# A change to a kernel

A Trainium2 kernel in raw Bass. Each change is traced through the code before it is run; then its result is given, and at the end why.

## The inputs

From the reference program:

~~~python
kernel_name = 'mk_adj_resnorm_d1_adj_r2_269e8a'
_drawn_inputs = setup_inputs
def setup_inputs(seed: int=0):
    np.random.seed(seed)
    _w = jnp.asarray
    def _rec_inputs():
        import jax
        import jax.numpy as jnp
        _gk = jax.random.key(seed)
        x = -9.806e-05 + 1 * jax.random.normal(jax.random.fold_in(_gk, 1), (8192, 128), jnp.float32)
        _a = jax.random.bernoulli(jax.random.fold_in(_gk, 2), 0.000976562, (8192, 8192))
        _a = jnp.logical_or(_a, jnp.swapaxes(_a, -1, -2))
        _a = jnp.logical_or(_a, jnp.eye(8192, dtype=bool))
        _af = _a.astype(jnp.float32)
        adj = _af
        return (x, adj)
    x, adj = _rec_inputs()
    def _L0_gnn_setup():
        import jax, jax.numpy as jnp
        import numpy as np
        N, F_IN, HEADS, F_OUT = (2048, 128, 4, 32)
        DENSITY = 0.05
        key = jax.random.key(seed)
        k_x, k_adj, k_w, k_as, k_ad, k_b = jax.random.split(key, 6)
        x = jax.random.normal(k_x, (N, F_IN), dtype=jnp.float32)
        adj = (jax.random.uniform(k_adj, (N, N)) < DENSITY).astype(jnp.float32)
        adj = jnp.maximum(adj, jnp.eye(N, dtype=jnp.float32))
        weight = jax.random.normal(k_w, (HEADS * F_OUT, F_IN), dtype=jnp.float32) * 0.1
        att_src = jax.random.normal(k_as, (1, HEADS, F_OUT), dtype=jnp.float32) * 0.1
        att_dst = jax.random.normal(k_ad, (1, HEADS, F_OUT), dtype=jnp.float32) * 0.1
        bias = jax.random.normal(k_b, (HEADS * F_OUT,), dtype=jnp.float32) * 0.1
        return {'x': x, 'adj_matrix': adj, 'weight': weight, 'att_src': att_src, 'att_dst': att_dst, 'bias': bias}
    _L0_gnn_all = _L0_gnn_setup()
    _L0_gnn_in = {k: v for k, v in _L0_gnn_all.items() if k in ('weight', 'att_src', 'att_dst', 'bias')}
    del _L0_gnn_all
    return {'x': x, 'adj': adj, 'L0_gnn_weight': _L0_gnn_in['weight'], 'L0_gnn_att_src': _L0_gnn_in['att_src'], 'L0_gnn_att_dst': _L0_gnn_in['att_dst'], 'L0_gnn_bias': _L0_gnn_in['bias']}
def setup_inputs(seed=0):
    import zlib
    import numpy as np
    out = dict(_drawn_inputs(seed))
    spreads = {}
    factors = {}
    for name, (base, spread) in spreads.items():
        noise = np.random.default_rng([zlib.crc32(name.encode()), seed]).standard_normal(out[name].shape)
        drawn = base * np.exp(spread * noise) if base else spread * noise
        out[name] = jnp.asarray(drawn.astype(out[name].dtype))
    for name, factor in factors.items():
        out[name] = (out[name] * factor).astype(out[name].dtype)
    return out
~~~

## The kernel

This version passes the check below.

~~~python
from contextlib import ExitStack
import concourse.bass as bass
from concourse import mybir
P = 128
F32 = mybir.dt.float32
FP16 = mybir.dt.float16
FP8 = mybir.dt.float8e4
U16 = mybir.dt.uint16
ALU = mybir.AluOpType
ACT = mybir.ActivationFunctionType
AX_X = mybir.AxisListType.X
EPS = 1e-5
SLOPE = 0.2
LO = 2.0 ** 11
HI_SCALE = 2.0 ** 8
STEEP = 2.0 ** 64
def gat_kernel(nc, x, xT, adj, weight, weightT, att_src, att_dst, bias, out):
    N, F = x.shape
    H, FO = att_src.shape[1], att_src.shape[2]
    assert F == P and H * FO == P and H == 4
    NT = N // P
    G = 4
    NG = NT // G
    MB = 4
    MC = MB * P
    NCH = N // MC
    W = FO + 1
    VA = 4 * W
    VQ = 2 * W
    RING = 4
    UNIT = 2
    AU = 4
    UPC = NG // UNIT
    SPLIT = 2
    EXTRA = (1, 3, 6, 9, 12, 14)
    XB = 8
    NXB = NT // XB
    NQ = 4
    QT = NT // NQ
    GPQ = NG // NQ
    assert QT * H * W == MB * H * VA
    scratch = nc.dram_tensor("dst_scores_dram", (NT, H, P), F32, kind="Internal").ap()
    with ExitStack() as ctx:
        def sb(name, shape, dt):
            return ctx.enter_context(nc.sbuf_tensor(name, shape, dt))
        def sem(name):
            return ctx.enter_context(nc.semaphore(name))
        passed = {name: sem(f"passed_{name}") for name in ("act", "dve", "pe")}
        psum = ctx.enter_context(nc.psum_tensor("psum", [P, 2 * MB, 512], F32))
        vals_am_raw = sb("vals_am", [P, NT * H * VA // 2], F32)
        vals_am = vals_am_raw[:].bitcast(FP16).rearrange("p (t h w) -> p t h w", t=NT, h=H)
        xt_sb = vals_am_raw[:, 0:N]
        vals_a = sb("vals_a", [P, NT, H, VQ], FP16)
        masks_raw = sb("masks_raw", [P, RING * H * G * MC // 4], F32)
        masks = masks_raw[:].bitcast(FP8).rearrange("p (r h t m) -> p r h t m", r=RING, h=H, t=G)
        masks16 = masks_raw[:].bitcast(U16).rearrange("p (r h x) -> p r h x", r=RING, h=H)
        feat = masks_raw[:].rearrange("p (t h f) -> p t h f", t=NT, h=H)
        adj8 = sb("adj8", [P, AU, UNIT, G, MC], FP8)
        adj16 = adj8[:].rearrange("p a u t m -> p a u (t m)").bitcast(U16)
        drow = sb("drow", [P, 2, MB, H, P], F32)
        x_res = sb("x_res", [P, 2, MB, F], F32)
        stage_raw = sb("stage_raw", [P, MB * H * VA], F32)
        parts = stage_raw[:].rearrange("p (g s k w) -> p g s k w", g=MB * H, s=2, k=2)
        q_tmp = sb("q_tmp", [P, QT * H * W], F32)
        comb = q_tmp[:, 0:MB * H * VA // 2]
        tot = q_tmp[:, MB * H * VA // 2:MB * H * (VA // 2 + W)].rearrange(
            "p (x w) -> p x w", w=W)
        y = sb("y", [P, MB, F], F32)
        y_out = sb("y_out", [P, MB, F], F32)
        w_nat = sb("w_nat", [P, F], F32)
        w_ext = sb("w_ext", [P, F + 2 * H], F32)
        att_col = sb("att_col", [P, 2], F32)
        head_rows = sb("head_rows", [P, H], F32)
        att_diag = sb("att_diag", [P, 2, H], F32)
        bias_b = sb("bias_b", [P, F], F32)
        ident = sb("ident", [P, P], F32)
        s_col = sb("s_col", [P, NT, H], F32)
        d_col = sb("d_col", [P, NT, H], F32)
        d_tr = sb("d_tr", [P, 2, P], F32)
        s_max1 = sb("s_max1", [P, H], F32)
        s_max = sb("s_max", [P, H], F32)
        s_neg = sb("s_neg", [P, NT, H], F32)
        s_steep = sb("s_steep", [P, NT, H], F32)
        s_shift = sb("s_shift", [P, NT, H], F32)
        d_shift = sb("d_shift", [P, NT, H], F32)
        p_exp = sb("p_exp", [P, NT, H], F32)
        q_exp = sb("q_exp", [P, NT, H], F32)
        ab_arg = sb("ab_arg", [P, NT, H, 2], F32)
        ab = sb("ab", [P, NT, H, 2, 2], F32)
        den_inv = sb("den_inv", [P, MB * H, 1], F32)
        bn = sb("bn", [P, MB, 6], F32)
        mv = sb("mv", [P, MB, 2], F32)
        rstd = sb("rstd", [P, MB, 1], F32)
        half = sb("half", [P, MB, 1], F32)
        params_loaded = sem("params_loaded")
        att_loaded = sem("att_loaded")
        att_ready = sem("att_ready")
        xt_loaded = [sem(f"xt_loaded{i}") for i in range(NXB)]
        ident_zeroed = sem("ident_zeroed")
        ident_ready = sem("ident_ready")
        bias_loaded = sem("bias_loaded")
        att_proj = sem("att_proj")
        w_ext_ready = sem("w_ext_ready")
        projected = sem("projected")
        feat_copied = sem("feat_copied")
        scores_copied = sem("scores_copied")
        d_transposed = sem("d_transposed")
        d_tr_ready = sem("d_tr_ready")
        d_stored = sem("d_stored")
        dve_step = sem("dve_step")
        max1_ready = sem("max1_ready")
        max_ready = sem("max_ready")
        exp_args = sem("exp_args")
        exps_ready = sem("exps_ready")
        exps_scaled = sem("exps_scaled")
        p_products = sem("p_products")
        q_products = sem("q_products")
        his_ready = sem("his_ready")
        los_ready = sem("los_ready")
        vals_ready = sem("vals_ready")
        drow_loaded = [sem(f"drow_loaded{i}") for i in range(2)]
        xres_loaded = [sem(f"xres_loaded{i}") for i in range(2)]
        adj_loaded = [sem(f"adj_loaded{i}") for i in range(AU)]
        slot_free = sem("slot_free")
        act_masks = sem("act_masks")
        dve_masks = sem("dve_masks")
        masks_ready = sem("masks_ready")
        block_done = sem("block_done")
        block_free = sem("block_free")
        pool_step = sem("pool_step")
        den_ready = sem("den_ready")
        den_inverted = sem("den_inverted")
        y_ready = sem("y_ready")
        var_ready = sem("var_ready")
        rstd_ready = sem("rstd_ready")
        bn_done = sem("bn_done")
        mv_ready = sem("mv_ready")
        out_ready = sem("out_ready")
        out_stored = sem("out_stored")
        xT_b = xT.rearrange("f (b n) -> b f n", b=NXB)
        adj_u = adj.rearrange("(u t p) m -> u p t m", u=UPC, t=UNIT * G)
        x_c = x.rearrange("(c j p) f -> c p j f", c=NCH, j=MB)
        out_c = out.rearrange("(c j p) f -> c p j f", c=NCH, j=MB)
        drow_c = scratch.rearrange("(c j) h p -> c (j h p)", c=NCH)
        def times_head_factor(engine, tmp, h, e, tiles, done):
            ev = e[:, tiles].rearrange("p t h -> p (t h)").unsqueeze(2)
            tv = tmp[:].rearrange("p (x w) -> p x w", w=W)
            engine.tensor_tensor(tv[:, :, 0:FO], h[:, tiles].rearrange("p t h f -> p (t h) f"),
                                 ev.to_broadcast([P, QT * H, FO]), ALU.mult).then_inc(done, 1)
            engine.tensor_copy(tv[:, :, FO:W], ev).then_inc(done, 1)
        block = ctx.enter_context(nc.Block())
        @block.sync
        def _(sp):
            for k, att in enumerate((att_src, att_dst)):
                sp.dma_start(att_col[:, k:k + 1], att.rearrange("a h f -> (h f) a")).then_inc(att_loaded, 16)
            sp.dma_start(w_nat[:], weight).then_inc(params_loaded, 16)
            sp.dma_start(w_ext[:, 0:F], weightT).then_inc(params_loaded, 16)
            for b in range(NXB):
                sp.dma_start(xt_sb[:, b * XB * P:(b + 1) * XB * P], xT_b[b]).then_inc(xt_loaded[b], 16)
            sp.dma_start(bias_b[:], bias.rearrange("(a f) -> a f", a=1).to_broadcast([P, F])).then_inc(
                bias_loaded, 16)
            sp.wait_ge(d_tr_ready, 1)
            sp.dma_start(scratch.rearrange("(k t) h p -> (t h) k p", k=2), d_tr[:]).then_inc(d_stored, 16)
            sp.wait_ge(d_stored, 16)
            def load_scores(c, k):
                sp.dma_start(drow[:, k].rearrange("p j h m -> p (j h m)"),
                             drow_c[bass.ds(c, 1), :].to_broadcast([P, MB * H * P])).then_inc(drow_loaded[k], 16)
            def load_x(c, k):
                sp.dma_start(x_res[:, k], x_c[bass.ds(c, 1)].rearrange("a p j f -> p (a j) f")).then_inc(
                    xres_loaded[k], 16)
            def store_chunk(c):
                sp.wait_ge(out_ready, c + 1)
                sp.dma_start(out_c[bass.ds(c, 1)].rearrange("a p j f -> p (a j) f"), y_out[:]).then_inc(
                    out_stored, 16)
            for k in range(2):
                load_scores(k, k)
                load_x(k, k)
            with sp.Fori(0, NCH // 2 - 1) as i:
                for k in range(2):
                    sp.wait_ge(act_masks, NG * (2 * i + k + 1))
                    sp.wait_ge(dve_masks, NG * (2 * i + k + 1))
                    load_scores(2 * i + k + 2, k)
                    store_chunk(2 * i + k)
                    load_x(2 * i + k + 2, k)
            store_chunk(NCH - 2)
            store_chunk(NCH - 1)
            sp.wait_ge(out_stored, 16 * NCH)
        @block.gpsimd
        def _(pool):
            nc.gpsimd.memset(ident[:], 0.0).then_inc(ident_zeroed, 1)
            pool.wait_ge(ident_zeroed, 1)
            nc.gpsimd.affine_select(out=ident[:], in_=ident[:], compare_op=ALU.not_equal, fill=1.0, base=0,
                                    pattern=[[-1, P]], channel_multiplier=1).then_inc(ident_ready, 1)
            nc.gpsimd.memset(half[:], -0.5).then_inc(pool_step, 1)
            def load_adj(u):
                if u >= AU:
                    pool.wait_ge(slot_free, RING + UNIT * (u - AU + 1))
                pool.dma_start(adj8[:, u % AU].rearrange("p u t m -> p (u t) m"),
                               adj_u[u % UPC][:, :, (u // UPC) * MC:(u // UPC + 1) * MC]).then_inc(
                                   adj_loaded[u % AU], 16)
            STEPS = 6
            def combine(c):
                n = 1 + STEPS * c
                pool.wait_ge(block_free, MB * (c + 2))
                sums = stage_raw[:].rearrange("p (x w) -> p x w", w=W)
                abv = ab[:, c * MB:(c + 1) * MB].rearrange("p j h s k -> p (j h s k)").unsqueeze(2)
                nc.gpsimd.tensor_tensor(sums, sums, abv.to_broadcast([P, 4 * MB * H, W]), ALU.mult).then_inc(
                    pool_step, 1)
                pool.wait_ge(pool_step, n + 1)
                hl = stage_raw[:].rearrange("p (x k w) -> p x k w", k=2, w=W)
                nc.gpsimd.tensor_tensor(comb.rearrange("p (x w) -> p x w", w=W), hl[:, :, 0], hl[:, :, 1],
                                        ALU.add).then_inc(pool_step, 1)
                pool.wait_ge(pool_step, n + 2)
            def total(c):
                c2 = comb.rearrange("p (x s w) -> p x s w", s=2, w=W)
                nc.gpsimd.tensor_tensor(tot, c2[:, :, 0], c2[:, :, 1], ALU.add).then_inc(den_ready, 1)
            def residual(c):
                n = 3 + STEPS * c
                k = c % 2
                pool.wait_ge(xres_loaded[k], 16 * (c // 2 + 1))
                xv = x_res[:, k]
                nc.gpsimd.tensor_tensor(xv, xv, bias_b[:].unsqueeze(1).to_broadcast([P, MB, F]), ALU.add).then_inc(
                    pool_step, 1)
                pool.wait_ge(den_inverted, c + 1)
                yv = y[:].rearrange("p j (h f) -> p (j h) f", h=H)
                nc.gpsimd.tensor_tensor(yv, tot[:, :, 0:FO], den_inv[:].to_broadcast([P, MB * H, FO]),
                                        ALU.mult).then_inc(pool_step, 1)
                pool.wait_ge(pool_step, n + 2)
                nc.gpsimd.tensor_tensor(y[:], y[:], xv, ALU.add).then_inc(y_ready, 1)
            def inverse_std(c, n):
                pool.wait_ge(mv_ready, c + 1)
                nc.gpsimd.tensor_scalar(rstd[:], mv[:, :, 1:2], EPS, None, ALU.add).then_inc(pool_step, 1)
                pool.wait_ge(pool_step, n + 1)
                nc.gpsimd.tensor_tensor(rstd[:], rstd[:], half[:], ALU.pow).then_inc(rstd_ready, 1)
            def normalise(c):
                n = 6 + STEPS * c
                inverse_std(c, n - 1)
                nc.gpsimd.tensor_tensor(y[:], y[:], mv[:, :, 0:1].to_broadcast([P, MB, F]), ALU.subtract).then_inc(
                    pool_step, 1)
                pool.wait_ge(pool_step, n + 1)
                pool.wait_ge(rstd_ready, c + 1)
                if c:
                    pool.wait_ge(out_stored, 16 * c)
                nc.gpsimd.tensor_tensor(y_out[:], y[:], rstd[:].to_broadcast([P, MB, F]), ALU.mult).then_inc(
                    out_ready, 1)
            def chunk(c):
                for u in range(UPC):
                    if c or u >= AU:
                        load_adj(c * UPC + u)
                    if c and u == 3:
                        combine(c - 1)
                        total(c - 1)
                    if c and u == 4:
                        residual(c - 1)
                    if c and u == 6:
                        normalise(c - 1)
            for u in range(AU):
                load_adj(u)
            pool.wait_ge(max1_ready, 1)
            nc.gpsimd.partition_all_reduce(s_max[:], s_max1[:], P, bass.bass_isa.ReduceOp.max).then_inc(max_ready, 1)
            for q in range(NQ):
                tiles = slice(q * QT, (q + 1) * QT)
                if q == 0:
                    pool.wait_ge(exps_scaled, 1)
                    pool.wait_ge(feat_copied, NXB)
                else:
                    pool.wait_ge(his_ready, 2 * q)
                    pool.wait_ge(los_ready, 2 * q)
                times_head_factor(nc.gpsimd, q_tmp, feat, q_exp, tiles, q_products)
            pool.wait_ge(bias_loaded, 16)
            for c in range(NCH):
                chunk(c)
            inverse_std(NCH - 1, 1 + STEPS * (NCH - 1))
        @block.scalar
        def _(act):
            for b in range(NXB):
                act.wait_ge(projected, b + 1)
                src = psum[:, MB * (b % 2):MB * (b % 2 + 1), 0:2 * (F + 2 * H)].rearrange(
                    "p a (t f) -> p a t f", t=2)[:, :, :, 0:F]
                dst = feat[:, b * XB:(b + 1) * XB].rearrange("p (a t) h f -> p a t (h f)", t=2)
                nc.scalar.activation(dst, src, ACT.Copy).then_inc(feat_copied, 1)
            act.wait_ge(exp_args, 1)
            nc.scalar.activation(p_exp[:], s_shift[:], ACT.Exp)
            nc.scalar.activation(q_exp[:], s_shift[:], ACT.Exp, scale=SLOPE)
            nc.scalar.activation(ab[:, :, :, :, 0], ab_arg[:], ACT.Exp).then_inc(exps_ready, 1)
            def high_parts(q):
                va = vals_am[:, q * QT:(q + 1) * QT].rearrange("p t h w -> p (t h) w")
                vq = vals_a[:, q * QT:(q + 1) * QT].rearrange("p t h w -> p (t h) w")
                pt = stage_raw[:].rearrange("p (x w) -> p x w", w=W)
                qt = q_tmp[:].rearrange("p (x w) -> p x w", w=W)
                act.wait_ge(p_products, 2 * (q + 1))
                nc.scalar.activation(va[:, :, 0:W], pt, ACT.Copy, scale=1.0 / LO).then_inc(his_ready, 1)
                act.wait_ge(q_products, 2 * (q + 1))
                nc.scalar.activation(va[:, :, 2 * W:3 * W], qt, ACT.Copy, scale=-1.0 / LO)
                nc.scalar.activation(vq[:, :, 0:W], qt, ACT.Copy, scale=1.0 / LO).then_inc(his_ready, 1)
            def negated_low(q):
                va = vals_am[:, q * QT:(q + 1) * QT].rearrange("p t h w -> p (t h) w")
                vq = vals_a[:, q * QT:(q + 1) * QT].rearrange("p t h w -> p (t h) w")
                act.wait_ge(los_ready, 2 * (q + 1))
                nc.scalar.activation(va[:, :, 3 * W:4 * W], vq[:, :, W:2 * W], ACT.Copy, scale=-1.0).then_inc(
                    vals_ready, 1)
            def compare(c, k, g):
                act.wait_ge(slot_free, NG * c + g + 1)
                act.sem_inc(passed["act"], 1)
                heads = [(h, t) for h in range(SPLIT) for t in range(G)] + [(SPLIT, 0)] * (g in EXTRA)
                for h, t in heads:
                    n = g * G + t
                    last = nc.scalar.activation(
                        masks[:, g % RING, h, t, :].rearrange("p (j m) -> p j m", j=MB), drow[:, k, :, h, :],
                        ACT.Sigmoid, scale=STEEP, bias=s_steep[:, n, h:h + 1], saturate=False)
                last.then_inc(act_masks, 1)
            def copy_out(c, first=False):
                for j in range(MB):
                    if j < MB - 1:
                        act.wait_ge(block_done, (MB - 1) * c + j + 1)
                    else:
                        act.wait_ge(slot_free, RING + NG * (c + 1))
                    if j == 0 and not first:
                        act.wait_ge(den_ready, c)
                    nc.scalar.activation(
                        stage_raw[:, j * H * VA:(j + 1) * H * VA].rearrange("p (a w) -> p a w", a=2),
                        psum[:, 2 * j:2 * j + 2, 0:2 * VA], ACT.Copy).then_inc(block_free, 1)
            def chunk(c, k, loads, tail):
                act.wait_ge(drow_loaded[k], 16 * loads)
                for g in range(NG):
                    compare(c, k, g)
                    if g == 2 and tail:
                        copy_out(c - 1, first=tail == "first")
            high_parts(0)
            act.wait_ge(drow_loaded[0], 16)
            for g in range(NG):
                if g < NQ:
                    compare(0, 0, g)
                    negated_low(g)
                    if g + 1 < NQ:
                        high_parts(g + 1)
                else:
                    compare(0, 0, g)
            chunk(1, 1, 1, "first")
            with act.Fori(1, NCH // 2) as i:
                chunk(2 * i, 0, i + 1, True)
                chunk(2 * i + 1, 1, i + 1, True)
            copy_out(NCH - 1)
        @block.vector
        def _(dve):
            steps = [0]
            def link(ins):
                steps[0] += 1
                ins.then_inc(dve_step, 1)
                dve.wait_ge(dve_step, steps[0])
            link(nc.vector.memset(head_rows[:], 0.0))
            for h in range(H):
                link(nc.vector.memset(head_rows[h * FO:(h + 1) * FO, h:h + 1], 1.0))
            dve.wait_ge(att_loaded, 32)
            nc.vector.tensor_tensor(att_diag[:], att_col[:].unsqueeze(2).to_broadcast([P, 2, H]),
                                    head_rows[:].unsqueeze(1).to_broadcast([P, 2, H]), ALU.mult).then_inc(
                                        att_ready, 1)
            dve.wait_ge(params_loaded, 32)
            dve.wait_ge(att_proj, 1)
            nc.vector.tensor_copy(w_ext[:, F:F + 2 * H], psum[:, 2 * MB - 1, 0:2 * H]).then_inc(w_ext_ready, 1)
            for b in range(NXB):
                dve.wait_ge(feat_copied, b + 1)
                src = psum[:, MB * (b % 2):MB * (b % 2 + 1), 0:2 * (F + 2 * H)].rearrange(
                    "p a (t f) -> p a t f", t=2)
                for k, col in enumerate((s_col, d_col)):
                    dst = col[:, b * XB:(b + 1) * XB].rearrange("p (a t) h -> p a t h", t=2)
                    last = nc.vector.tensor_copy(dst, src[:, :, :, F + k * H:F + (k + 1) * H])
                last.then_inc(scores_copied, 1)
            dve.wait_ge(scores_copied, NXB)
            nc.vector.tensor_reduce(s_max1[:], s_col[:].rearrange("p t h -> p h t"), AX_X, ALU.max).then_inc(
                max1_ready, 1)
            nc.vector.tensor_scalar(s_neg[:], s_col[:], -1.0, None, ALU.mult)
            link(nc.vector.tensor_scalar(s_steep[:], s_col[:], STEEP, None, ALU.mult))
            dve.wait_ge(d_transposed, 1)
            nc.vector.tensor_copy(d_tr[:], psum[:, 0, 0:2 * P].rearrange("p (k m) -> p k m", k=2)).then_inc(
                d_tr_ready, 1)
            dve.wait_ge(max_ready, 1)
            sm = s_max[:].unsqueeze(1).to_broadcast([P, NT, H])
            nc.vector.tensor_tensor(s_shift[:], s_col[:], sm, ALU.subtract)
            link(nc.vector.tensor_tensor(d_shift[:], d_col[:], sm, ALU.add))
            nc.vector.tensor_scalar(ab_arg[:, :, :, 0], d_shift[:], 1.0 - SLOPE, 0.0, ALU.mult, ALU.min)
            nc.vector.tensor_scalar(ab_arg[:, :, :, 1], d_shift[:], SLOPE - 1.0, 0.0, ALU.mult, ALU.min).then_inc(
                exp_args, 1)
            dve.wait_ge(exps_ready, 1)
            nc.vector.tensor_scalar(q_exp[:], q_exp[:], HI_SCALE * LO, None, ALU.mult).then_inc(exps_scaled, 1)
            link(nc.vector.tensor_scalar(p_exp[:], p_exp[:], HI_SCALE * LO, None, ALU.mult))
            nc.vector.tensor_scalar(ab[:, :, :, :, 1], ab[:, :, :, :, 0], 1.0 / LO, None, ALU.mult)
            dve.wait_ge(feat_copied, NXB)
            def p_of(q):
                if q:
                    dve.wait_ge(his_ready, 2 * q)
                    dve.wait_ge(los_ready, 2 * q)
                times_head_factor(nc.vector, stage_raw, feat, p_exp, slice(q * QT, (q + 1) * QT), p_products)
            def low_parts(q):
                va = vals_am[:, q * QT:(q + 1) * QT].rearrange("p t h w -> p (t h) w")
                vq = vals_a[:, q * QT:(q + 1) * QT].rearrange("p t h w -> p (t h) w")
                pt = stage_raw[:].rearrange("p (x w) -> p x w", w=W)
                qt = q_tmp[:].rearrange("p (x w) -> p x w", w=W)
                for r, (tmp, v, made) in enumerate(((pt, va, p_products), (qt, vq, q_products))):
                    dve.wait_ge(made, 2 * (q + 1))
                    dve.wait_ge(his_ready, 2 * q + r + 1)
                    nc.vector.scalar_tensor_tensor(out=v[:, :, W:2 * W], in0=v[:, :, 0:W], scalar=-LO, in1=tmp,
                                                   op0=ALU.mult, op1=ALU.add).then_inc(los_ready, 1)
            def masks_of(c, k, g):
                r = g % RING
                dve.wait_ge(slot_free, NG * c + g + 1)
                dve.sem_inc(passed["dve"], 1)
                for h in range(SPLIT, H):
                    for t in range(int(h == SPLIT and g in EXTRA), G):
                        n = g * G + t
                        last = nc.vector.tensor_scalar(
                            masks[:, r, h, t, :].rearrange("p (j m) -> p j m", j=MB), drow[:, k, :, h, :],
                            s_neg[:, n, h:h + 1], None, ALU.is_gt, saturate=False)
                last.then_inc(dve_masks, 1)
            def and_adj(c, g):
                r = g % RING
                u = g // UNIT
                dve.wait_ge(adj_loaded[u % AU], 16 * ((UPC // AU) * c + u // AU + 1))
                for lo, hi, done in ((0, SPLIT, act_masks), (SPLIT, H, dve_masks)):
                    dve.wait_ge(done, NG * c + g + 1)
                    m = masks16[:, r, lo:hi]
                    a = adj16[:, u % AU, g % UNIT].unsqueeze(1).to_broadcast([P, hi - lo, G * MC // 2])
                    nc.vector.tensor_tensor(m, m, a, ALU.bitwise_and).then_inc(masks_ready, 1)
            def invert(c):
                dve.wait_ge(den_ready, c + 1)
                nc.vector.reciprocal(den_inv[:], tot[:, :, FO:W]).then_inc(den_inverted, 1)
            def stats(c):
                dve.wait_ge(y_ready, c + 1)
                for j in range(MB):
                    last = nc.vector.bn_stats(bn[:, j], y[:, j])
                last.then_inc(bn_done, 1)
                dve.wait_ge(bn_done, c + 1)
                dve.sem_inc(passed["dve"], 1)
                for j in range(MB):
                    last = nc.vector.bn_aggr(mv[:, j], bn[:, j])
                last.then_inc(mv_ready, 1)
            def chunk(c, k, loads, tail):
                dve.wait_ge(drow_loaded[k], 16 * loads)
                for g in range(NG):
                    masks_of(c, k, g)
                    and_adj(c, g)
                    if tail and g == 9:
                        invert(c - 1)
                    if tail and g == 11:
                        stats(c - 1)
            p_of(0)
            dve.wait_ge(drow_loaded[0], 16)
            for g in range(NG):
                if g < NQ:
                    dve.wait_ge(p_products, 2 * (g + 1))
                    dve.wait_ge(q_products, 2 * (g + 1))
                    masks_of(0, 0, g)
                    low_parts(g)
                    and_adj(0, g)
                    if g + 1 < NQ:
                        p_of(g + 1)
                else:
                    masks_of(0, 0, g)
                    and_adj(0, g)
            chunk(1, 1, 1, True)
            with dve.Fori(1, NCH // 2) as i:
                chunk(2 * i, 0, i + 1, True)
                chunk(2 * i + 1, 1, i + 1, True)
            e = NCH - 1
            last_sums = stage_raw[:].rearrange("p (j x k w) -> p j x k w", j=MB, k=2, w=W)
            cj = q_tmp[:, 0:2 * H * W].rearrange("p (x w) -> p x w", w=W)
            c2 = q_tmp[:, 0:2 * H * W].rearrange("p (x s w) -> p x s w", s=2, w=W)
            tj = tot[:, 0:H]
            dve.wait_ge(xres_loaded[e % 2], 16 * NCH // 2)
            dve.wait_ge(y_ready, e)
            dve.wait_ge(out_stored, 16 * e)
            link(nc.vector.tensor_tensor(x_res[:, e % 2], x_res[:, e % 2],
                                         bias_b[:].unsqueeze(1).to_broadcast([P, MB, F]), ALU.add))
            for j in range(MB):
                dve.wait_ge(block_free, MB * NCH + j + 1)
                abj = ab[:, MB * e + j].rearrange("p h s k -> p (h s) k")[:, :, 0:1]
                link(nc.vector.scalar_tensor_tensor(out=cj, in0=last_sums[:, j, :, 1], scalar=1.0 / LO,
                                                    in1=last_sums[:, j, :, 0], op0=ALU.mult, op1=ALU.add))
                link(nc.vector.tensor_tensor(cj, cj, abj.to_broadcast([P, 2 * H, W]), ALU.mult))
                link(nc.vector.tensor_tensor(tj, c2[:, :, 0], c2[:, :, 1], ALU.add))
                link(nc.vector.reciprocal(den_inv[:, 0:H], tj[:, :, FO:W]))
                link(nc.vector.tensor_tensor(y[:, j].rearrange("p (h f) -> p h f", h=H), tj[:, :, 0:FO],
                                             den_inv[:, 0:H].to_broadcast([P, H, FO]), ALU.mult))
                link(nc.vector.tensor_tensor(y[:, j], y[:, j], x_res[:, e % 2, j], ALU.add))
                link(nc.vector.bn_stats(bn[:, j], y[:, j]))
                last = nc.vector.bn_aggr(mv[:, j], bn[:, j])
            last.then_inc(mv_ready, 1)
            dve.wait_ge(mv_ready, NCH)
            dve.wait_ge(rstd_ready, NCH)
            for j in range(MB):
                last = nc.vector.tensor_scalar(y_out[:, j], y[:, j], mv[:, j, 0:1], rstd[:, j],
                                               ALU.subtract, ALU.mult)
            last.then_inc(out_ready, 1)
        @block.tensor
        def _(pe):
            pe.sem_inc(slot_free, RING)
            pe.wait_ge(params_loaded, 32)
            pe.wait_ge(att_ready, 1)
            nc.tensor.matmul(psum[:, 2 * MB - 1, 0:2 * H], w_nat[:], att_diag[:].rearrange("p k h -> p (k h)"), start=True, stop=True).then_inc(
                att_proj, 1)
            pe.wait_ge(w_ext_ready, 1)
            for b in range(NXB):
                pe.wait_ge(xt_loaded[b], 16)
                if b >= 2:
                    pe.wait_ge(feat_copied, b - 1)
                    pe.wait_ge(scores_copied, b - 1)
                for i in range(XB):
                    o = (i % 2) * (F + 2 * H)
                    last = nc.tensor.matmul(psum[:, MB * (b % 2) + i // 2, o:o + F + 2 * H],
                                            xt_sb[:, (b * XB + i) * P:(b * XB + i + 1) * P], w_ext[:], start=True, stop=True,
                                            skip_group_check=True)
                last.then_inc(projected, 1)
            pe.wait_ge(ident_ready, 1)
            pe.wait_ge(feat_copied, NXB)
            pe.wait_ge(scores_copied, NXB)
            for k in range(2):
                last = nc.tensor.matmul(psum[:, 0, k * P:(k + 1) * P],
                                        d_col[:, k * NT // 2:(k + 1) * NT // 2].rearrange("p t h -> p (t h)"),
                                        ident[:], start=True, stop=True, skip_group_check=True)
            last.then_inc(d_transposed, 1)
            pe.wait_ge(d_tr_ready, 1)
            pe.sem_inc(block_free, MB)
            with pe.Fori(0, NCH) as c:
                for g in range(NG):
                    r = g % RING
                    pe.wait_ge(masks_ready, 2 * (NG * c + g + 1))
                    pe.sem_inc(passed["pe"], 1)
                    if g % GPQ == 0:
                        pe.wait_ge(vals_ready, g // GPQ + 1)
                    for j in range(MB):
                        if g == 0:
                            pe.wait_ge(block_free, MB * c + j + 1)
                            pe.sem_inc(passed["pe"], 1)
                        js = slice(j * P, (j + 1) * P)
                        for t in range(G):
                            n = g * G + t
                            first, final = n == 0, n == NT - 1
                            for h in range(H):
                                o = (h % 2) * VA
                                nc.tensor.matmul(psum[:, 2 * j + h // 2, o:o + VA], masks[:, r, h, t, js],
                                                 vals_am[:, n, h, :], start=first and h % 2 == 0, stop=False,
                                                 skip_group_check=True)
                            for a in range(2):
                                o = psum[:, 2 * j + a, 0:2 * VA].rearrange("p (h w) -> p h w", h=2)[:, :, VQ:VA]
                                last = nc.tensor.matmul(o, adj8[:, g // UNIT % AU, g % UNIT, t, js], vals_a[:, n, 2 * a:2 * a + 2, :],
                                                        start=False, stop=final, skip_group_check=True)
                        if g == NG - 1 and j < MB - 1:
                            last.then_inc(block_done, 1)
                    last.then_inc(slot_free, 1)
    return nc
_INS = ['x', 'xT', 'adj', 'L0_gnn_weight', 'weightT', 'L0_gnn_att_src', 'L0_gnn_att_dst', 'L0_gnn_bias']
def kernel(**inputs):
    import numpy as _np
    import concourse.bacc as _bacc
    from concourse import mybir as _mybir
    from concourse.bass_utils import run_bass_kernel_spmd as _run
    laid = {k: _np.asarray(v) for k, v in inputs.items()}
    laid['xT'] = laid['x'].T
    laid['weightT'] = laid['L0_gnn_weight'].T
    nc = _bacc.Bacc("TRN2", target_bir_lowering=False, num_devices=1)
    arrays, args = {}, []
    for name in _INS:
        a = _np.ascontiguousarray(laid[name])
        arrays[f"in_{name}_dram"] = a
        args.append(nc.dram_tensor(f"in_{name}_dram", a.shape, _mybir.dt.from_np(a.dtype), kind="ExternalInput").ap())
    out = nc.dram_tensor("out_dram", laid['x'].shape, _mybir.dt.float32, kind="ExternalOutput").ap()
    gat_kernel(nc, *args, out)
    r = _run(nc, [arrays], core_ids=[0])
    return r.results[0]["out_dram"]
~~~

## The check

Each version is built for the chip and then run in the instruction-level simulator with its race detector on. The run must end, and the outputs must be finite and agree with the reference within bounds. A version can fail by a data race, a semaphore race, a deadlock, NaN or inf, wrong values, a read of memory that it has not written, or a refusal by the build. The simulator fills memory that was never written with NaN and refuses most reads of bytes that still belong to an earlier tile.

## Change 1, to the kernel above

~~~diff
--- before.py
+++ after.py
@@ -38,6 +38,7 @@
     NQ = 4
     QT = NT // NQ
     GPQ = NG // NQ
+    BUILD_AT = (0, 4, 8)
     assert QT * H * W == MB * H * VA
     scratch = nc.dram_tensor("dst_scores_dram", (NT, H, P), F32, kind="Internal").ap()
     with ExitStack() as ctx:
@@ -50,11 +51,12 @@
         vals_am_raw = sb("vals_am", [P, NT * H * VA // 2], F32)
         vals_am = vals_am_raw[:].bitcast(FP16).rearrange("p (t h w) -> p t h w", t=NT, h=H)
         xt_sb = vals_am_raw[:, 0:N]
+        feat = vals_am_raw[:, NT * H * VA // 4:NT * H * VA // 4 + NT * F].rearrange(
+            "p (t h f) -> p t h f", t=NT, h=H)
         vals_a = sb("vals_a", [P, NT, H, VQ], FP16)
         masks_raw = sb("masks_raw", [P, RING * H * G * MC // 4], F32)
         masks = masks_raw[:].bitcast(FP8).rearrange("p (r h t m) -> p r h t m", r=RING, h=H, t=G)
         masks16 = masks_raw[:].bitcast(U16).rearrange("p (r h x) -> p r h x", r=RING, h=H)
-        feat = masks_raw[:].rearrange("p (t h f) -> p t h f", t=NT, h=H)
         adj8 = sb("adj8", [P, AU, UNIT, G, MC], FP8)
         adj16 = adj8[:].rearrange("p a u t m -> p a u (t m)").bitcast(U16)
         drow = sb("drow", [P, 2, MB, H, P], F32)
@@ -92,6 +94,7 @@
         mv = sb("mv", [P, MB, 2], F32)
         rstd = sb("rstd", [P, MB, 1], F32)
         half = sb("half", [P, MB, 1], F32)
+        minus = sb("minus", [P, QT * H], F32)
         params_loaded = sem("params_loaded")
         att_loaded = sem("att_loaded")
         att_ready = sem("att_ready")
@@ -191,7 +194,9 @@
             pool.wait_ge(ident_zeroed, 1)
             nc.gpsimd.affine_select(out=ident[:], in_=ident[:], compare_op=ALU.not_equal, fill=1.0, base=0,
                                     pattern=[[-1, P]], channel_multiplier=1).then_inc(ident_ready, 1)
-            nc.gpsimd.memset(half[:], -0.5).then_inc(pool_step, 1)
+            nc.gpsimd.memset(half[:], -0.5)
+            nc.gpsimd.memset(minus[:], -1.0).then_inc(pool_step, 1)
+            pool.wait_ge(pool_step, 1)
             def load_adj(u):
                 if u >= AU:
                     pool.wait_ge(slot_free, RING + UNIT * (u - AU + 1))
@@ -267,6 +272,13 @@
                     pool.wait_ge(his_ready, 2 * q)
                     pool.wait_ge(los_ready, 2 * q)
                 times_head_factor(nc.gpsimd, q_tmp, feat, q_exp, tiles, q_products)
+                if q:
+                    pool.wait_ge(his_ready, 2 * (q + 1))
+                    pool.wait_ge(los_ready, 2 * (q + 1))
+                    nc.gpsimd.tensor_tensor(
+                        vals_am[:, tiles].rearrange("p t h w -> p (t h) w")[:, :, VQ:VA],
+                        vals_a[:, tiles].rearrange("p t h w -> p (t h) w"),
+                        minus[:].unsqueeze(2).to_broadcast([P, QT * H, VQ]), ALU.mult).then_inc(vals_ready, 1)
             pool.wait_ge(bias_loaded, 16)
             for c in range(NCH):
                 chunk(c)
@@ -289,16 +301,20 @@
                 pt = stage_raw[:].rearrange("p (x w) -> p x w", w=W)
                 qt = q_tmp[:].rearrange("p (x w) -> p x w", w=W)
                 act.wait_ge(p_products, 2 * (q + 1))
+                act.wait_ge(q_products, 2 * (q + 1))
                 nc.scalar.activation(va[:, :, 0:W], pt, ACT.Copy, scale=1.0 / LO).then_inc(his_ready, 1)
-                act.wait_ge(q_products, 2 * (q + 1))
-                nc.scalar.activation(va[:, :, 2 * W:3 * W], qt, ACT.Copy, scale=-1.0 / LO)
                 nc.scalar.activation(vq[:, :, 0:W], qt, ACT.Copy, scale=1.0 / LO).then_inc(his_ready, 1)
-            def negated_low(q):
-                va = vals_am[:, q * QT:(q + 1) * QT].rearrange("p t h w -> p (t h) w")
-                vq = vals_a[:, q * QT:(q + 1) * QT].rearrange("p t h w -> p (t h) w")
-                act.wait_ge(los_ready, 2 * (q + 1))
-                nc.scalar.activation(va[:, :, 3 * W:4 * W], vq[:, :, W:2 * W], ACT.Copy, scale=-1.0).then_inc(
-                    vals_ready, 1)
+            def negated_first():
+                va = vals_am[:, 0:QT].rearrange("p t h w -> p (t h) w")
+                vq = vals_a[:, 0:QT].rearrange("p t h w -> p (t h) w")
+                for k in range(2):
+                    if k:
+                        act.wait_ge(los_ready, 2)
+                    else:
+                        act.wait_ge(his_ready, 2)
+                    last = nc.scalar.activation(va[:, :, (2 + k) * W:(3 + k) * W], vq[:, :, k * W:(k + 1) * W],
+                                                ACT.Copy, scale=-1.0)
+                last.then_inc(vals_ready, 1)
             def compare(c, k, g):
                 act.wait_ge(slot_free, NG * c + g + 1)
                 act.sem_inc(passed["act"], 1)
@@ -327,15 +343,12 @@
                     if g == 2 and tail:
                         copy_out(c - 1, first=tail == "first")
             high_parts(0)
+            negated_first()
             act.wait_ge(drow_loaded[0], 16)
             for g in range(NG):
-                if g < NQ:
-                    compare(0, 0, g)
-                    negated_low(g)
-                    if g + 1 < NQ:
-                        high_parts(g + 1)
-                else:
-                    compare(0, 0, g)
+                compare(0, 0, g)
+                if g in BUILD_AT:
+                    high_parts(BUILD_AT.index(g) + 1)
             chunk(1, 1, 1, "first")
             with act.Fori(1, NCH // 2) as i:
                 chunk(2 * i, 0, i + 1, True)
@@ -439,24 +452,20 @@
                 for g in range(NG):
                     masks_of(c, k, g)
                     and_adj(c, g)
+                    if tail and g == 7:
+                        invert(c - 1)
                     if tail and g == 9:
-                        invert(c - 1)
-                    if tail and g == 11:
                         stats(c - 1)
             p_of(0)
+            low_parts(0)
             dve.wait_ge(drow_loaded[0], 16)
             for g in range(NG):
-                if g < NQ:
-                    dve.wait_ge(p_products, 2 * (g + 1))
-                    dve.wait_ge(q_products, 2 * (g + 1))
-                    masks_of(0, 0, g)
-                    low_parts(g)
-                    and_adj(0, g)
-                    if g + 1 < NQ:
-                        p_of(g + 1)
-                else:
-                    masks_of(0, 0, g)
-                    and_adj(0, g)
+                masks_of(0, 0, g)
+                and_adj(0, g)
+                if g in BUILD_AT:
+                    p_of(BUILD_AT.index(g) + 1)
+                if g - 1 in BUILD_AT:
+                    low_parts(BUILD_AT.index(g - 1) + 1)
             chunk(1, 1, 1, True)
             with dve.Fori(1, NCH // 2) as i:
                 chunk(2 * i, 0, i + 1, True)
~~~

### Trace

1. Hunks in order.
- `BUILD_AT = (0, 4, 8)`: new Python constant.
- `feat` moves from `masks_raw` to `vals_am_raw`, starting at `NT * H * VA // 4`.
- New SBUF tile `minus`, [128, QT*H] F32. Pool memsets it after `half`; one `pool_step` increment now follows the pair, then a wait for 1.
- Pool's q loop gains, for q >= 1, waits on `his_ready` and `los_ready` at 2(q+1), a multiply into `vals_am` columns VQ:VA and a `vals_ready` increment.
- `high_parts`: the `q_products` wait moves up and the negated activation goes. `negated_low` becomes `negated_first`, for quarter 0 only.
- Scalar chunk 0: `high_parts(1..3)` after groups 0, 4, 8.
- Vector chunk tail: `invert` at g 7, `stats` at g 9.
- Vector chunk 0: `low_parts(0)` comes early, `p_of(1..3)` after groups 0, 4, 8, `low_parts(1..3)` after groups 1, 5, 9; the old `p_products`/`q_products` waits before `masks_of` go.

2. Constants. N=8192, so NT=64, G=4, NG=16, W=33, VA=132, VQ=66, RING=4, UNIT=2, AU=4, UPC=8, NQ=4, QT=16, GPQ=4.

3. Does `feat` fit and avoid live data? `vals_am_raw` has 64*4*66 = 16896 words. `feat` covers 8448 to 16640, inside the tile. `xt_sb` covers 0 to 8192, so the ScalarE copies into `feat` never touch `xt_sb` while TensorE still reads it.

4. Does building `vals_am` overwrite `feat` too early? A quarter of `vals_am` is 16*264 = 4224 words. Quarters 0 and 1 fill 0 to 8448, below `feat`, and `xt_sb` is dead once `feat_copied` reaches NXB. Quarter 2 fills 8448 to 12672: feat quarters 0 and 1, plus 128 words of feat quarter 2 (12544 to 14592). Quarter 3 fills 12672 to 16896: the rest of feat quarter 2 and all of quarter 3.
The first writer of quarter q is `va[:, :, 0:W]`, behind `act.wait_ge(p_products, 2 * (q + 1))` and `act.wait_ge(q_products, 2 * (q + 1))`, so both readers of feat quarter q are done. The moved `q_products` wait closes this. Feat quarter 3 starts at 14592, above quarter 2's end, so it survives until its own products.

5. Are the masks safe without the removed product waits? Those waits kept `masks_of` off `feat` while it lay in `masks_raw`. With `feat` elsewhere, nothing of `feat` remains there, and ring slots are guarded by `slot_free`.

6. Quarter 0. Vector `p_of(0)` gives `p_products` 2; Pool q=0 gives `q_products` 2 after `exps_scaled` and `feat_copied`. ScalarE's `high_parts(0)` gives `his_ready` 2, vector `low_parts(0)` gives `los_ready` 2, and `negated_first` waits for his 2, then los 2, and raises `vals_ready` to 1. No cycle appears here.

7. Pool's new multiply for q=1. Operands: `vals_a` fp16 [128, 64, 66], `minus` F32 broadcast, output fp16; all SBUF, no PSUM. `minus` is written by the memset, and `pool.wait_ge(pool_step, 1)` follows. The input columns are complete at his 4 and los 4. `vals_ready` 2 then comes from Pool; his 4 needs `high_parts(1)`, which stands behind `negated_first` in ScalarE's strict FIFO, so the order of the increments holds.

8. Run vector chunk 0 by hand. g=0: masks, `and_adj(0,0)`, `p_of(1)` (his 2 and los 2 are met). g=1: masks, and, `low_parts(1)`: it needs `p_products` 4, `q_products` 4, his 4. Pool q=1 supplies q 4; ScalarE supplies his 3 and 4 after `compare(0,0,0)`. Los reaches 4, Pool multiplies, `vals_ready` 2. g=4: `slot_free` 5 needs TensorE's group 0, which needs only `vals_ready` 1. After g=4 comes `p_of(2)`; after g=5 `low_parts(2)`; los 6, his 6, `vals_ready` 3. The first trips move.

9. Middle trip, g=8. `masks_of(0,0,8)` needs `slot_free` 9, TensorE through group 4, which needs `vals_ready` 2: met. Then `and_adj(0, 8)` has u = 8//2 = 4, and waits `adj_loaded[0]` for 16*(0 + 1 + 1) = 32. Who loads unit 4? Before the q loop, `for u in range(AU): load_adj(u)` issues units 0 to 3 only, leaving `adj_loaded[0]` at 16. Unit 4 is issued by `chunk(0)` under `if c or u >= AU`, which stands after the whole q loop and `bias_loaded` on Pool's stream.

10. Can Pool leave the q loop by then? At q=3 Pool issues its products once his 6 and los 6 are met, then waits at `pool.wait_ge(his_ready, 2 * (q + 1))`, that is 8. `his_ready` 7 and 8 come from `high_parts(3)`, which ScalarE issues after `compare(0,0,8)` and which begins with `p_products >= 8`. Those last two products come from `p_of(3)`: `BUILD_AT.index(8) + 1` is 3, and the line stands after `and_adj(0, g)` for g=8. So `p_of(3)` is behind the wait for 32.

11. The cycle: vector at `and_adj(0,8)` waits for Pool's `load_adj(4)`; Pool waits for his 8; ScalarE waits for `p_products` 8; vector gives them only after `and_adj(0,8)`. Could another instruction raise `adj_loaded[0]`? Only `load_adj` increments it, and only Pool calls `load_adj`. Could `p_products` reach 8 otherwise? `times_head_factor` with `p_products` is called only in `p_of`, twice per quarter; the count stands at 6. The wait never ends, whatever the timing.
In the earlier version all four quarters were started by g=3, using units 0 and 1, so Pool reached `load_adj(4)` while the vector engine still had units 2 and 3 to consume.

12. Remaining places. `invert` at g 7 waits for `den_ready` from Pool's `total` at u=3, and `stats` at g 9 for `y_ready` from `residual` at u=4, issued after `load_adj` of unit 4; the loads for groups 8 and 9 precede the wait for `den_inverted`, so no cycle shows there. `half` and its `pow` are ordered by the `pool_step` wait that follows both memsets. `minus` adds 256 bytes per partition, small.

13. Weighing. The relocation of `feat` is ordered by the product waits, and no race or uninitialised read shows in the quarters that run. The stop at group 8 of chunk 0 is certain on every schedule and comes before any output is stored. The forecast is a hang of vector, Pool and ScalarE, with TensorE starved of masks behind them.

Verdict before the run: it deadlocks (chance of passing: 2 in 100).

### Result

The version deadlocked.

~~~text
DeadlockException: Deadlock detected!
simulate(): machine quiescent with 5 timeline(s) still parked — deadlock:
  Core 0: ACT waits for DVE, DVE waits for PL, PL waits for ACT.
  The program has branches, so an instruction said to be still to come may never run.
  Core 0: ACT is stuck at I-873 (EventSemaphore, just before kernel.py:305): p_products (Sem131) is 6 and must be >= 8. DVE I-1809 (TensorTensor, kernel.py:151) would add 1, but comes 4 instructions after I-1803, where DVE is stuck; 1 more instruction would add to it.
  Core 0: DVE is stuck at I-1803 (EventSemaphore, just before kernel.py:436): adj_loaded0 (Sem140) is 16 and must be >= 32. PL I-175 (DMACopy, kernel.py:203) would add 16, but comes 3 instructions after I-171, where PL is stuck; 30 more instructions would add to it.
  Core 0: PL is stuck at I-171 (EventSemaphore, just before kernel.py:278): his_ready (Sem133) is 6 and must be >= 8. ACT I-874 (Activation, kernel.py:305) would add 1, but comes 1 instruction after I-873, where ACT is stuck; 1 more instruction would add to it.
  Core 0: SP is stuck at I-84 (EventSemaphore, just before kernel.py:169): act_masks (Sem145) is 9 and must be >= 16. ACT I-886 (Activation, kernel.py:324) would add 1, but comes 12 instructions after I-873, where ACT is stuck; 54 more instructions would add to it.
  Core 0: PE is stuck at I-3787 (EventSemaphore, just before kernel.py:549): masks_ready (Sem147) is 16 and must be >= 18. DVE I-1804 (TensorTensor, kernel.py:436) would add 1, but comes 1 instruction after I-1803, where DVE is stuck; 111 more instructions would add to it.
~~~

## Trying a fix

Steps 9 to 11 found it: DVE's `adj_loaded0` at 16 of 32, PL's `his_ready` at 6 of 8 and ACT's `p_products` at 6 of 8 close the ring. A repair must finish `p_of(3)` and `low_parts(3)` before `and_adj(0, 8)`; moving `BUILD_AT` does both.

~~~diff
--- before.py
+++ after.py
@@ -39,5 +39,5 @@
     QT = NT // NQ
     GPQ = NG // NQ
-    BUILD_AT = (0, 4, 8)
+    BUILD_AT = (0, 3, 6)
     assert QT * H * W == MB * H * VA
     scratch = nc.dram_tensor("dst_scores_dram", (NT, H, P), F32, kind="Internal").ap()
~~~

`p_of(3)` now follows group 6 and `low_parts(3)` group 7, so `his_ready` and `los_ready` reach 8 on units 0 to 3 alone. Pool then issues unit 4, needing only `slot_free` 6. TensorE's `vals_ready` counts still arrive before groups 4, 8 and 12 need them. The remaining risk is a race or wrong value that the stop hid, in the relocated `feat` or the shifted `invert` and `stats`; the product waits and semaphore chains appear to cover both. Chance of passing: 88 in 100.

The patched version passed the check.

The run confirms that chunk 0 gets past group 8 and that the moved `feat`, `invert` and `stats` pass in the simulator; the version was not run on a chip. The patch cures the fault and gives up one group of spacing between builds. "A repair must finish `p_of(3)` and `low_parts(3)` before `and_adj(0, 8)`" is too strict: issuing unit 4 before Pool's wait for 8 would also break the ring, though it is untested. "needing only `slot_free` 6" is false: Pool also waits for `bias_loaded` at 16 first.

## Why change 1 failed

The deciding rule comes from the code: each queue waits in program order, so an increment behind another wait cannot come before that wait is met. In the first kernel `p_of(3)` followed group 2, and Pool's q loop had no wait at 2(q + 1), so nothing of group 8 stood before unit 4. A chip would hang too; the debugging page of the Trainium skill lists unsatisfiable semaphore waits as a usual cause of hangs.

The trace in hindsight. The forecast was right, and for the real cause. Steps 9 to 11 decided it. One detail in step 11 does not hold: `p_of` calls `times_head_factor` once per quarter, and that call adds two to `p_products`. The count of 6 is right.

Step 8's early trips agree with TensorE's `masks_ready` of 16, eight groups finished. The moved `feat` (step 4) was used only in part in the failing run, and the earlier `invert` and `stats` (step 12), which start in chunk 1, were never reached. The patched version leaves them as they are, and it passed the simulator.

To carry over. When work on one queue is put off to later loop trips and another queue gains a wait for it, find the first trip that needs something the waiting queue issues only after that wait. The put-off work must come before that need, or the needed thing must be issued before the wait. Here the trip number decided it: group 8 is the first to need adjacency unit 4.
